# A change to a kernel

A Trainium2 kernel in raw Bass. Each change is traced through the code before it is run; then its result is given, and at the end why.

## The inputs

From the reference program:

~~~python
kernel_name = 'mk_adj_seq_d2_adj_256_106f50'
~~~

The reference program's inputs, by name, type and shape:

~~~text
x: float32 [64, 256, 256]
adj: int32 [64, 256, 256]
L0_gnn_Wq: float32 [256, 256]
L0_gnn_bq: float32 [256]
L0_gnn_Wk: float32 [256, 256]
L0_gnn_bk: float32 [256]
L0_gnn_Wv: float32 [4, 256, 256]
L0_gnn_bv: float32 [4, 256]
L0_gnn_Wo: float32 [256, 256]
L0_gnn_bo: float32 [256]
L0_gnn_W1: float32 [256, 1024]
L0_gnn_b1: float32 [1024]
L0_gnn_W2: float32 [1024, 256]
L0_gnn_b2: float32 [256]
L0_gnn_g1: float32 [256]
L0_gnn_beta1: float32 [256]
L0_gnn_g2: float32 [256]
L0_gnn_beta2: float32 [256]
L1_gnn_Wq: float32 [256, 256]
L1_gnn_Wk: float32 [256, 256]
L1_gnn_Wv: float32 [256, 256]
L1_gnn_Wffn: float32 [256, 512]
L1_gnn_g1: float32 [256]
L1_gnn_b1: float32 [256]
L1_gnn_g2: float32 [256]
L1_gnn_b2: float32 [256]
~~~

## The kernel

This version passes the check below. Parts that the changes do not touch are left out, as marked.

~~~python
import concourse.bass as bass
from concourse import mybir
from contextlib import ExitStack
G, N, D = 64, 256, 256
H = 8
DH = D // H
FF = 1024
P = 128
NT = N // P
KT = D // P
FT = FF // P
GH = P // DH
NG = H // GH
PAIRS = H // 2
CH = 2
NCH = FT // CH
STK = 3 * DH
TALL = STK + 2
SHIFT = P
# ... lines 20 to 25 stand in the diff
STAGED = 4
FIRST = 2
# ... lines 28 to 33 left out
AX = mybir.AxisListType
class Signal:
    def __init__(self, sem, per):
        self.sem, self.per = sem, per
    def at(self, graph, n=None):
        return graph * self.per + (self.per if n is None else n)
# ... lines 40 to 44 left out
def ran(graph, back):
    if Path.general:
        return False
    return not isinstance(graph, int) or 0 <= graph - back < G
def slot(h):
    return h % GH * NG + h // GH
# ... lines 51 to 61 left out
def build(nc, x, xT, adj, adjT, w):
    ctx = ExitStack()
    with ctx:
        out = w["out"]
        def sb(name, shape, dt=F32):
            return ctx.enter_context(nc.sbuf_tensor(name, shape, dt))
        def hilo(name, shape):
            return sb(name + "_hi", shape, F32R), sb(name + "_lo", shape, F32R)
        def sem(name):
            return ctx.enter_context(nc.semaphore(name))
# ... lines 72 to 81 left out
        fold_c = sb("fold_c", [P, 3, KT])
        bv0_c, b2_c, b2_n = fold_c[:, 0], fold_c[:, 1], fold_c[:, 2]
# ... lines 84 to 90 stand in the diff
        power = sb("power", [P, NT])
        eps = sb("eps", [P, NT])
        known = sb("known", [P, 1])
# ... lines 94 to 100 stand in the diff
        rel1 = sb("rel1", [P, NT, N], BF16)
        off_q = sb("off_q", [P, NT, N], BF16)
# ... lines 103 to 106 left out
        stack_r = sb("stack_r", [STK, 2, H, N], F32R)
# ... lines 108 to 110 left out
        leaky_s = sb("leaky_s", [P, SLOTS, 2, NT, N])
        adj_q = sb("adj_q", [P, NT, N], I32)
        low_r = sb("low_r", [P, PAIRS, 2, NT])
# ... lines 114 to 118 left out
        masked_p = probs1, leaky_s[:, 1:3].rearrange("p s k t n -> p (s k) t n")
# ... lines 120 to 124 left out
        act = sb("act", [P, SLOTS, CH, N])
        act_hi, act_lo = hilo("act_r", [P, SLOTS, CH, N])
# ... lines 127 to 135 left out
        rstd = sb("rstd", [P, 4, 2, NT])
        pair = [ctx.enter_context(nc.psum_tensor(f"pair{s}", [P, 2, NT, N], F32)) for s in range(4)]
# ... lines 138 to 144 stand in the diff
        ld_xt, ld_xn, ld_adj_a = sig("ld_xt", 16), sig("ld_xn", 16), sig("ld_adj_a", 16)
        ld_adj_r = sig("ld_adj_r", 16)
        xt_hi_done, xt_split = sig("xt_hi_done"), sig("xt_split")
        rel1_done, off_done = sig("rel1_done"), sig("off_done")
        q_mm, v_mm = sig("q_mm", 2), sig("v_mm", 2)
        qk_hi_done, qk_split, v_done = sig("qk_hi_done", 2), sig("qk_split", 2), sig("v_done", 2)
        stacked_a = [sig(f"stacked_a{h}", 16 * 3) for h in range(GH)]
        sa_mm, mx_a_done, amt_mm = sig("sa_mm", PAIRS), sig("mx_a_done", PAIRS), sig("amt_mm")
        ashift_hi, ashift, ashifted = sig("ashift_hi"), sig("ashift"), sig("ashifted", 32)
        sta_mm, probs_a, probs1_done = sig("sta_mm", PAIRS), sig("probs_a", PAIRS), sig("probs1_done", PAIRS)
# ... lines 155 to 158 left out
        LN_A, LN_M, LN_H, LN_O = range(4)
        ln_stats = [sig(n + "_stats", 2) for n in ln]
        ln_mv = [sig(n + "_mv", 2) for n in ln]
        ln_var = [sig(n + "_var") for n in ln]
        ln_rstd = [sig(n + "_rstd") for n in ln]
        ln_mid = [sig(n + "_mid", 2) for n in ln]
        ln_done = [sig(n + "_done", 2) for n in ln]
        x1t_mm, x1t_hi_done, x1t_split = sig("x1t_mm"), sig("x1t_hi_done"), sig("x1t_split")
        up_mm, act_done, act_hi_done, act_split = (sig("up_mm", NCH), sig("act_done", NCH),
                                                   sig("act_hi_done", NCH), sig("act_split", NCH))
        down_mm, down_part, res_m_done = sig("down_mm"), sig("down_part", NCH - 1), sig("res_m_done")
# ... lines 170 to 172 left out
        stacked_r = [sig(f"stacked_r{h}", 16 * 3) for h in range(GH)]
        sr_mm, low_done, leaky_done, low_r_done = (sig("sr_mm", PAIRS), sig("low_done", PAIRS), sig("leaky_done", PAIRS),
# ... lines 175 to 178 left out
        ffn_mm, ffn_part, x2k_done, stored = sig("ffn_mm"), sig("ffn_part"), sig("x2k_done"), sig("stored", 16)
# ... lines 180 to 187 left out
        ready = sem("ready")
# ... lines 189 to 217 left out
        def _(sp):
# ... lines 219 to 238 left out
            def body(g0, g1, g2, g3):
# ... lines 240 to 243 left out
                if g2 is not None:
                    sp.wait_ge(ashift.sem, ashift.at(g2))
                    for s in range(2):
                        sp.dma_start(stack_a[STK + s:STK + s + 1, 0, :, :].bitcast(F32),
                                     shift_a[32 * s:32 * s + H, :].bitcast(F32)).then_inc(ashifted.sem, 16)
# ... lines 249 to 265 left out
                if g0 is not None:
                    sp.wait_ge(ln_done[LN_O].sem, ln_done[LN_O].at(g0))
                    sp.dma_start(out[g0 - path.general * G].rearrange("(t p) c -> p t c", p=P), result[:]).then_inc(stored.sem, 16)
# ... lines 269 to 294 left out
            sp.wait_ge(stored.sem, stored.at(G - 1))
            sp.wait_ge(flag_ready, 1)
            found = sp.value_load(flag[0:1, 0:1], min_val=0, max_val=P)
            with sp.If(found > 0):
                path.general = True
                with sp.Fori(0, G) as i:
                    graph = i + G
                    sp.wait_ge(stored.sem, stored.before(graph))
# ... lines 303 to 306 left out
                sp.wait_ge(stored.sem, stored.at(2 * G - 1))
                path.general = False
        @block.gpsimd
        def _(pool):
            nc.gpsimd.memset(ident[:], 0.0).then_inc(pool_ready, 1)
# ... lines 312 to 314 left out
            nc.gpsimd.memset(carrier[:], 0.0).then_inc(pool_ready, 1)
# ... lines 316 to 321 left out
            def make_rstd(k, graph):
                nc.gpsimd.tensor_tensor(rstd[:, k, 0, :], mv[:, k, :, 1], eps[:], ALU.add).then_inc(ln_var[k].sem, 1)
# ... lines 324 to 332 left out
            def residual():
                for t in range(NT):
                    last = nc.gpsimd.tensor_tensor(x2k[:, t], x2[:, t], norm[:, LB2], ALU.add)
# ... lines 336 to 347 left out
            def body(g0, g1, g2, g3):
                if g1 is not None:
                    pool.wait_ge(att_hi_done.sem, att_hi_done.at(g1))
                    low(att_lo[:], att[:], att_hi[:]).then_inc(att_split.sem, 1)
                    pool.wait_ge(ln_mv[LN_A].sem, ln_mv[LN_A].at(g1))
                    make_rstd(LN_A, g1)
                    pool.wait_ge(act_hi_done.sem, act_hi_done.at(g1, 1))
                    low(act_lo[:, 0], act[:, 0], act_hi[:, 0]).then_inc(act_split.sem, 1)
                    pool.wait_ge(act_hi_done.sem, act_hi_done.at(g1, 2))
                    low(act_lo[:, 1], act[:, 1], act_hi[:, 1]).then_inc(act_split.sem, 1)
                    pool.wait_ge(act_hi_done.sem, act_hi_done.at(g1, 3))
                    low(act_lo[:, 2], act[:, 2], act_hi[:, 2]).then_inc(act_split.sem, 1)
                    pool.wait_ge(act_hi_done.sem, act_hi_done.at(g1))
                    low(act_lo[:, 0], act[:, 0], act_hi[:, 0]).then_inc(act_split.sem, 1)
                if g3 is not None:
# ... lines 363 to 371 stand in the diff
                    make_rstd(LN_M, g1)
                if g2 is not None:
                    pool.wait_ge(probs_a.sem, probs_a.at(g2, 1))
                    pool.wait_ge(rel1_done.sem, rel1_done.at(g2))
                    masked(0).then_inc(probs1_done.sem, 1)
# ... lines 377 to 383 stand in the diff
                    pool.wait_ge(probs_a.sem, probs_a.at(g2, 3))
                    masked(2).then_inc(probs1_done.sem, 1)
                    pool.wait_ge(probs_a.sem, probs_a.at(g2))
# ... lines 387 to 389 left out
                if g0 is not None:
                    pool.wait_ge(ln_mv[LN_O].sem, ln_mv[LN_O].at(g0))
                    make_rstd(LN_O, g0)
# ... lines 393 to 395 left out
            with pool.If(found > 0):
                path.general = True
                with pool.Fori(0, G) as i:
                    graph = i + G
                    pool.wait_ge(stored.sem, stored.before(graph))
# ... lines 401 to 406 left out
        def _(act_e):
# ... lines 408 to 417 left out
            nc.scalar.activation(b2_n, b2_c, ACT.Copy, scale=-1.0).then_inc(f_neg, 1)
# ... lines 419 to 423 left out
            def low(p, b):
                return nc.scalar.activation(leaky_s[:, p % SLOTS], pair[b][:], ACT.Copy, scale=ALPHA)
            def exp_rows(p):
# ... lines 427 to 433 stand in the diff
                for m in range(NG):
                    last = nc.scalar.activation(qk_hi[:, t, m], bank(b)[:, m], ACT.Identity, bias=col[:, m:m + 1])
                return last
            def gelu(c, b):
                for f in range(CH):
                    t = CH * c + f
                    last = nc.scalar.activation(act[:, c % SLOTS, f], bank(b)[:, f], ACT.Gelu, bias=b1_c[:, t:t + 1])
                return last
            def exp_cols(p, b):
                g, q = p // 2, p % 2
                return nc.scalar.activation(probs[:, g, 2 * q:2 * q + 2], pair[b][:], ACT.Exp, scale=SCALE)
            def body(g0, g1, g2, g3):
                if g0 is not None:
                    act_e.wait_ge(sr_mm.sem, sr_mm.at(g0))
                    low(3, B_RR[3]).then_inc(low_done.sem, 1)
                if g1 is not None:
                    act_e.wait_ge(up_mm.sem, up_mm.at(g1, 1))
                    gelu(0, B_UP[0]).then_inc(act_done.sem, 1)
                    act_e.wait_ge(up_mm.sem, up_mm.at(g1, 2))
                    gelu(1, B_UP[1]).then_inc(act_done.sem, 1)
                    act_e.wait_ge(up_mm.sem, up_mm.at(g1, 3))
                    gelu(2, B_UP[2]).then_inc(act_done.sem, 1)
                if g0 is not None:
                    act_e.wait_ge(turned_mm.sem, turned_mm.at(g0, 2))
                    copy(probs[:, :, 1], pair[B_TN[1]][:]).then_inc(probs_r.sem, 1)
                if g1 is not None:
                    act_e.wait_ge(act_split.sem, act_split.at(g1, 1))
# ... lines 461 to 467 stand in the diff
                    act_e.wait_ge(turned_mm.sem, turned_mm.at(g0, 3))
                    copy(probs[:, :, 2], pair[B_TN[2]][:]).then_inc(probs_r.sem, 1)
                    act_e.wait_ge(turned_mm.sem, turned_mm.at(g0))
                    copy(probs[:, :, 3], pair[B_TN[3]][:]).then_inc(probs_r.sem, 1)
                    act_e.wait_ge(pvr_mm.sem, pvr_mm.at(g0))
                    copy(att[:], bank(B_RV)).then_inc(att_r_done.sem, 1)
                if g2 is not None:
                    act_e.wait_ge(sta_mm.sem, sta_mm.at(g2, 1))
                    exp_cols(0, B_AC[0]).then_inc(probs_a.sem, 1)
                    act_e.wait_ge(sta_mm.sem, sta_mm.at(g2, 2))
                    exp_cols(1, B_AC[1]).then_inc(probs_a.sem, 1)
                if g1 is not None:
                    act_e.wait_ge(x2t_mm.sem, x2t_mm.at(g1))
                    copy(x2t_hi[:], bank(B_X2T)).then_inc(x2t_hi_done.sem, 1)
                if g2 is not None:
                    act_e.wait_ge(sta_mm.sem, sta_mm.at(g2, 3))
                    exp_cols(2, B_AC[2]).then_inc(probs_a.sem, 1)
                    act_e.wait_ge(sta_mm.sem, sta_mm.at(g2))
                    exp_cols(3, B_AC[3]).then_inc(probs_a.sem, 1)
                if g1 is not None:
                    act_e.wait_ge(rq_mm.sem, rq_mm.at(g1, 1))
                    copy(qk_hi[:, 0], bank(B_LQ)).then_inc(rqk_hi_done.sem, 1)
                    act_e.wait_ge(rq_mm.sem, rq_mm.at(g1))
                    copy(qk_hi[:, 1], bank(B_LK)).then_inc(rqk_hi_done.sem, 1)
                if g0 is not None:
                    act_e.wait_ge(n1t_mm.sem, n1t_mm.at(g0))
                    copy(n1t_hi[:], bank(B_N1T)).then_inc(n1t_hi_done.sem, 1)
                if g1 is not None:
                    act_e.wait_ge(rv_mm.sem, rv_mm.at(g1))
                    copy(v_r[:], bank(B_LV)).then_inc(rv_done.sem, 1)
                    act_e.wait_ge(sr_mm.sem, sr_mm.at(g1, 1))
                    low(0, B_RR[0]).then_inc(low_done.sem, 1)
# ... lines 500 to 510 stand in the diff
                    exp_rows(0).then_inc(exp_r_done.sem, 1)
                    act_e.wait_ge(low_r_done.sem, low_r_done.at(g1, 2))
# ... lines 513 to 516 left out
                if g1 is not None:
                    act_e.wait_ge(turned_mm.sem, turned_mm.at(g1, 1))
                    copy(probs[:, :, 0], pair[B_TN[0]][:]).then_inc(probs_r.sem, 1)
                    low(2, B_RR[2]).then_inc(low_done.sem, 1)
                if g3 is not None:
                    act_e.wait_ge(q_mm.sem, q_mm.at(g3))
# ... lines 523 to 532 left out
            with act_e.If(found > 0):
                path.general = True
                with act_e.Fori(0, G) as i:
                    graph = i + G
                    act_e.wait_ge(stored.sem, stored.before(graph))
# ... lines 538 to 540 left out
                    body(graph, None, None, None)
                path.general = False
# ... lines 543 to 549 stand in the diff
                nc.vector.tensor_copy(selr[32 * r:32 * r + 32, :], ident[0:32, c0:c0 + H]).then_inc(ready, 1)
            nc.vector.tensor_copy(stack_a[STK:TALL, 1].rearrange("p h n -> p (h n)"),
                                  ones[STK:TALL, 0:1].broadcast_to([TALL - STK, H * N])).then_inc(ready, 1)
# ... lines 553 to 557 left out
            def other_weights():
                dve.wait_ge(late_loaded, 16 * N_LATE)
                dve.wait_ge(f_done, 2)
                nc.vector.tensor_tensor(norm[:, E1], norm[:, E1], b2_row, ALU.add).then_inc(bias_done, 1)
                nc.vector.tensor_tensor(bias_f[:, 2 * D:], bias_f[:, 2 * D:], wo_row, ALU.add).then_inc(bias_done, 1)
# ... lines 563 to 565 left out
                nc.vector.tensor_tensor(bias_r[32:33, D:], bias_f[:, 2 * D:], bias_r[0:1, D:], ALU.subtract).then_inc(bias_done, 1)
                weights(FIRST_W, STAGES + FIRST_W)
# ... lines 568 to 578 stand in the diff
                                        W["wv"][0][:, :, r * D:(r + 1) * D], ALU.subtract).then_inc(ready, 1)
            def last_weights():
# ... lines 581 to 593 left out
            def statistics(k, src, graph):
# ... lines 595 to 597 left out
                nc.vector.tensor_copy(carrier[:, 0:1], carrier[:, 1:2])
                for t in range(NT):
                    nc.vector.bn_aggr(mv[:, k, t], stats[:, k, t]).then_inc(ln_mv[k].sem, 1)
            def centre(k, src, gain, dst):
                for t in range(NT):
                    nc.vector.scalar_tensor_tensor(dst[:, t], src[:, t], mv[:, k, t, 0:1], norm[:, gain], ALU.subtract,
                                                          ALU.mult).then_inc(ln_mid[k].sem, 1)
            def rescale(k, dst, offset):
                for t in range(NT):
                    nc.vector.scalar_tensor_tensor(dst[:, t], dst[:, t], rstd[:, k, 1, t:t + 1], offset(t),
                                                   ALU.mult, ALU.add).then_inc(ln_done[k].sem, 1)
            def further_terms(attn):
                i = attn - G
                dve.wait_ge(probs1_done.sem, probs1_done.at(attn))
                for k in range(TERMS):
# ... lines 613 to 628 left out
                    else:
# ... lines 630 to 638 left out
                        nc.vector.scalar_tensor_tensor(rel1[:], adj_a[:], 3, rel1[:], ALU.is_gt, ALU.add
                                                       ).then_inc(x_masked.sem, 1)
                dve.wait_ge(x_pv.sem, x_pv.at(i))
# ... lines 642 to 650 stand in the diff
            def biased_low(t, b, col):
                for m in range(NG):
                    last = nc.vector.scalar_tensor_tensor(qk_lo[:, t, m], bank(b)[:, m], col[:, m:m + 1],
                                                          qk_hi[:, t, m], ALU.add, ALU.subtract)
# ... lines 655 to 660 left out
            def body(g0, g1, g2, g3):
# ... lines 662 to 667 left out
                if g1 is not None:
                    dve.wait_ge(down_mm.sem, down_mm.at(g1))
                    nc.vector.tensor_tensor(res[:], bank(B_DN), x1[:], ALU.add).then_inc(res_m_done.sem, 1)
                    dve.wait_ge(res_m_done.sem, res_m_done.at(g1))
                    statistics(LN_M, res, g1)
                if g2 is not None:
# ... lines 674 to 691 stand in the diff
                if g1 is not None:
                    dve.wait_ge(x2t_hi_done.sem, x2t_hi_done.at(g1))
                    lo_part(x2t_lo, B_X2T, x2t_hi).then_inc(x2t_split.sem, 1)
                    dve.wait_ge(ld_adj_r.sem, ld_adj_r.at(g1))
                    nc.vector.tensor_scalar(off_q[:], adj_q[:], 0, NEG, ALU.is_le, ALU.mult).then_inc(off_done.sem, 1)
                if g0 is not None:
                    dve.wait_ge(ln_mv[LN_H].sem, ln_mv[LN_H].at(g0))
                    centre(LN_H, n1, LG1, n1)
                if g2 is not None and not path.general:
                    dve.wait_ge(rel1_done.sem, rel1_done.at(g2))
                    nc.vector.scalar_tensor_tensor(adj_a[:], adj_a[:], 0, rel1[:], ALU.is_equal, ALU.add,
                                                   accum_out=known[:]).then_inc(known_done.sem, 1)
                if g0 is not None:
                    dve.wait_ge(ln_mid[LN_H].sem, ln_mid[LN_H].at(g0))
                    dve.wait_ge(ln_rstd[LN_H].sem, ln_rstd[LN_H].at(g0))
                    rescale(LN_H, n1, row(LB1))
                if g1 is not None:
                    dve.wait_ge(rqk_hi_done.sem, rqk_hi_done.at(g1, 1))
                    nc.vector.tensor_tensor(qk_lo[:, 0], bank(B_LQ), qk_hi[:, 0], ALU.subtract).then_inc(rqk_split.sem, 1)
                    dve.wait_ge(rqk_hi_done.sem, rqk_hi_done.at(g1))
                    nc.vector.tensor_tensor(qk_lo[:, 1], bank(B_LK), qk_hi[:, 1], ALU.subtract).then_inc(rqk_split.sem, 1)
                if g0 is not None:
                    dve.wait_ge(n1t_hi_done.sem, n1t_hi_done.at(g0))
                    lo_part(n1t_lo, B_N1T, n1t_hi).then_inc(n1t_split.sem, 1)
# ... lines 716 to 720 left out
                if g0 is not None:
                    dve.wait_ge(ffn_mm.sem, ffn_mm.at(g0))
                    statistics(LN_O, bank(B_FFN), g0)
                    dve.wait_ge(ln_mv[LN_O].sem, ln_mv[LN_O].at(g0))
                    centre(LN_O, bank(B_FFN), LG2, result)
                if g1 is not None:
                    dve.wait_ge(low_done.sem, low_done.at(g1, 1))
                    leaky(0, B_RR[0]).then_inc(leaky_done.sem, 1)
                if g2 is not None:
                    dve.wait_ge(pv1_mm.sem, pv1_mm.at(g2))
                    dve.wait_ge(rden_a.sem, rden_a.at(g2))
                    nc.vector.tensor_tensor(att[:], bank(B_AO), att[:], ALU.mult).then_inc(att_a.sem, 1)
                    dve.wait_ge(att_a.sem, att_a.at(g2))
# ... lines 734 to 744 stand in the diff
                    nc.vector.tensor_tensor(res[:], bank(B_WO), xn[:], ALU.add).then_inc(res_a_done.sem, 1)
                    dve.wait_ge(res_a_done.sem, res_a_done.at(g2))
# ... lines 747 to 750 left out
                if g2 is not None:
                    dve.wait_ge(ln_mv[LN_A].sem, ln_mv[LN_A].at(g2))
                    centre(LN_A, res, G1, x1)
                    dve.wait_ge(ln_mid[LN_A].sem, ln_mid[LN_A].at(g2))
                    dve.wait_ge(ln_rstd[LN_A].sem, ln_rstd[LN_A].at(g2))
                    rescale(LN_A, x1, row(E1))
                if g1 is not None:
                    dve.wait_ge(low_done.sem, low_done.at(g1, 3))
                    leaky(2, B_RR[2]).then_inc(leaky_done.sem, 1)
# ... lines 760 to 764 left out
                    biased_low(1, B_K, bk_c).then_inc(qk_split.sem, 1)
                if g1 is not None:
# ... lines 767 to 773 stand in the diff
                    rescale(LN_O, result, lambda t: x2k[:, t])
                if g2 is not None:
                    dve.wait_ge(act_done.sem, act_done.at(g2, 1))
# ... lines 777 to 783 stand in the diff
                    dve.wait_ge(act_done.sem, act_done.at(g2, 3))
                    nc.vector.tensor_copy(act_hi[:, 2], act[:, 2]).then_inc(act_hi_done.sem, 1)
                if g3 is not None:
# ... lines 787 to 793 left out
                        weights(STAGES + FIRST_W, n_pieces - 4)
# ... lines 795 to 802 stand in the diff
                if g3 is not None:
# ... lines 804 to 808 left out
                    shift(bank(B_AMT)[0:H, 0, :], shift_a, g3, ashift_hi, ashift)
# ... lines 810 to 817 left out
            with dve.If(found > 0):
                path.general = True
                with dve.Fori(0, G) as i:
                    graph = i + G
                    dve.wait_ge(stored.sem, stored.before(graph))
# ... lines 823 to 828 left out
        def _(pe):
            mm = nc.tensor.matmul
            def products(dst, lhs, rhs, depth, start=True, stop=True, skip=False):
                steps = [(i, j, t) for i, j in ((0, 0), (0, 1), (1, 0)) for t in range(depth)]
                for n, (i, j, t) in enumerate(steps):
                    last = mm(dst, lhs(i, t), rhs(j, t), start=start and n == 0, stop=stop and n == len(steps) - 1,
                              skip_group_check=skip)
                return last
            def add_bias(dst, row, skip=False):
                return mm(dst, onesr[:], row, start=False, stop=True, skip_group_check=skip)
            def cols(pair, m):
                return lambda i, t: pair[i][:, t, m * P:(m + 1) * P]
            def whole(pair):
                return lambda j, t: pair[j][:, t, :]
            def transposed(b, src):
                for k in range(KT):
                    for t in range(NT):
                        last = nc.tensor.transpose(bank(b)[:, k, t * P:(t + 1) * P], src[:, t, k * P:(k + 1) * P], ident[:])
# ... lines 847 to 851 left out
            def values(b, g, v, pr, first, stop):
                for t in range(NT):
                    for h in range(GH):
                        last = mm(bank(b)[h * DH:(h + 1) * DH, g, :], v(t, g * GH + h), pr(h, t),
                                  start=first and t == 0, stop=stop and t == NT - 1, skip_group_check=True)
                return last
            def plain(g):
# ... lines 859 to 870 stand in the diff
                    for t in range(NT):
                        for c in range(NT):
                            last = nc.tensor.transpose(pair[b][:, k, c, t * P:(t + 1) * P],
                                                       leaky_s[:, p % SLOTS, k, t, c * P:(c + 1) * P], ident[:])
# ... lines 875 to 900 left out
            def down(c):
# ... lines 902 to 907 left out
                last.then_inc(down_mm.sem if c == NCH - 1 else down_part.sem, 1)
# ... lines 909 to 921 left out
            def maxima_turned(b):
                for t in range(NT):
                    last = nc.tensor.transpose(bank(b)[0:H, 0, t * P:(t + 1) * P], mx_a[:, t, :], ident[:])
                return last
            def half_ffn(xts, k0, first):
                for t in range(NT):
                    last = products(bank(B_FFN)[:, t], lambda i, k: xts[i][:, k, t * P:(t + 1) * P],
# ... lines 929 to 934 left out
            def further_values(graph):
# ... lines 936 to 938 left out
                for k in range(TERMS):
                    if k < 2:
                        pe.wait_ge(x_ready.sem, x_ready.at(i, 2 * k + 2))
                        for t in range(NT):
                            products(bank(B_X)[:, t], lambda a, c: parts[a][:, c, t * P:(t + 1) * P],
                                     lambda a, c: wx[a][:, 0, c, :], KT, stop=False)
                            last = mm(bank(B_X)[:, t], selr[:, 0:1].broadcast_to([SHIFT, P]), x_shift[:],
# ... lines 946 to 948 left out
                    for g in range(NG):
# ... lines 950 to 956 stand in the diff
            pe.wait_ge(f_neg, 1)
            wo_f, w1_f = staged(FOLD_W[0], pieces[FOLD_W[0]][0]), [staged(i, pieces[i][0]) for i in FOLD_W[1:]]
            mm(bank(B_X)[:, 0, 0:FT], ident[:], b1_c, start=True, stop=False, skip_group_check=True)
            for m in range(FT):
                for k in range(KT):
                    mm(bank(B_X)[:, 0, m:m + 1], w1_f[k][:, 0, m * P:(m + 1) * P], b2_n[:, k:k + 1],
                       start=False, stop=k == KT - 1, skip_group_check=True)
            for k in range(KT):
                last = mm(bank(B_X)[0:1, 1], bv0_c[:, k:k + 1], wo_f[:, k], start=k == 0, stop=k == KT - 1, skip_group_check=True)
            last.then_inc(f_mm, 1)
            pe.wait_ge(f_done, 2)
            pe.wait_ge(w_split, FIRST_W)
# ... lines 969 to 993 stand in the diff
                        pe.wait_ge(res_a_done.sem, res_a_done.at(g1 + 1))
                    pe.wait_ge(exp_r_done.sem, exp_r_done.at(g1, 1))
                    turn(0, B_TN[0]).then_inc(turned_mm.sem, 1)
                if g3 is not None:
                    projection("wk", (xt_hi, xt_lo), B_K).then_inc(q_mm.sem, 1)
                    pe.wait_ge(qk_split.sem, qk_split.at(g3, 1))
                    vee(1, B_V[1]).then_inc(v_mm.sem, 1)
                if g2 is not None:
# ... lines 1002 to 1011 stand in the diff
                    up(0, B_UP[0]).then_inc(up_mm.sem, 1)
                    if ran(g2, -1):
# ... lines 1014 to 1047 stand in the diff
                    down(2)
                if g1 is not None:
                    if ran(g1, -2):
# ... lines 1051 to 1053 left out
                if g3 is not None:
                    pe.wait_ge(mx_a_done.sem, mx_a_done.at(g3))
                    maxima_turned(B_AMT).then_inc(amt_mm.sem, 1)
# ... lines 1057 to 1059 left out
                if g2 is not None:
                    pe.wait_ge(act_split.sem, act_split.at(g2))
                    down(3)
                if g1 is not None:
                    if ran(g1, -2):
                        pe.wait_ge(ashift.sem, ashift.at(g1 + 2))
                    pe.wait_ge(probs_r.sem, probs_r.at(g1))
# ... lines 1067 to 1075 stand in the diff
                    pe.wait_ge(att_r_done.sem, att_r_done.at(g1))
                    transposed(B_HN, att).then_inc(hn_mm.sem, 1)
                if g2 is not None:
                    pe.wait_ge(ln_done[LN_M].sem, ln_done[LN_M].at(g2))
                    transposed(B_X2T, x2).then_inc(x2t_mm.sem, 1)
# ... lines 1081 to 1089 stand in the diff
                    score_cols(3, B_AC[3]).then_inc(sta_mm.sem, 1)
                if g2 is not None:
                    if ran(g2, -1):
                        pe.wait_ge(probs_a.sem, probs_a.at(g2 + 1, 3))
                    pe.wait_ge(x2t_split.sem, x2t_split.at(g2))
                    projection("lq", (x2t_hi, x2t_lo), B_LQ).then_inc(rq_mm.sem, 1)
                    projection("lk", (x2t_hi, x2t_lo), B_LK).then_inc(rq_mm.sem, 1)
                if g1 is not None:
                    if ran(g1, -2):
                        pe.wait_ge(probs_a.sem, probs_a.at(g1 + 2))
                    pe.wait_ge(ln_done[LN_H].sem, ln_done[LN_H].at(g1))
                    transposed(B_N1T, n1).then_inc(n1t_mm.sem, 1)
                if g3 is not None:
                    pe.wait_ge(probs_a.sem, probs_a.at(g3))
# ... lines 1104 to 1106 left out
                    half_ffn((n1t_hi, n1t_lo), 0, False).then_inc(ffn_mm.sem, 1)
                if g2 is not None:
# ... lines 1109 to 1115 stand in the diff
                    pe.wait_ge(probs1_done.sem, probs1_done.at(g3))
                    one(1).then_inc(pv1_mm.sem, 1)
# ... lines 1118 to 1121 left out
            mm(bank(0)[0:1, 0, 0:1], bad[:], ones[:, 0:1], start=True, stop=True).then_inc(bad_mm, 1)
            pe.wait_ge(flag_ready, 1)
            found = pe.value_load(flag[0:1, 0:1], min_val=0, max_val=P)
            with pe.If(found > 0):
                path.general = True
                with pe.Fori(0, G) as i:
                    graph = i + G
                    pe.wait_ge(stored.sem, stored.before(graph))
# ... lines 1130 to 1159 left out
~~~

## The check

Each version is built for the chip and then run in the instruction-level simulator with its race detector on. The run must end, and the outputs must be finite and agree with the reference within bounds. A version can fail by a data race, a semaphore race, a deadlock, NaN or inf, wrong values, a read of memory that it has not written, or a refusal by the build. The simulator fills memory that was never written with NaN and refuses most reads of bytes that still belong to an earlier tile. The race detector takes semaphore waits and drains, with what follows from them, as order. Queue order serves between TensorE's matmuls and transposes, except in the row-tile case below; on another engine it does not order a compute instruction's write after an earlier compute instruction's read, whatever the distance. It also counts as data races, when nothing orders them, two engines on one PSUM bank and 32-partition quadrant, reads included; two matmuls from different row tiles of one tiling mode into one bank and quadrant; and two Pool instructions in which different Q7 cores both read or both write the same 16 partitions, the cores being counted from each operand's start partition. A wait on an engine's compute instruction covers its earlier compute instructions. Most reads of SBUF or PSUM bytes last written under another tensor's name are refused, padding included.

## Change 1, to the kernel above

~~~diff
--- before.py
+++ after.py
@@ -20,6 +20,7 @@
 SLOTS = 3
 EPS = 1e-5
 NEG = -9e15
+FAR = 3e38
 ALPHA = 0.2
 SCALE = float(DH) ** -0.5
 TERMS = 3
@@ -84,7 +85,6 @@
         norm = sb("norm", [P, 8, D])
         G1, E1, G2, E2, LG1, LB1, LG2, LB2 = range(8)
         ident = sb("ident", [P, P])
-        identb = sb("identb", [P, P], BF16)
         ones = sb("ones", [P, P])
         onesr = sb("onesr", [SHIFT, P], F32R)
         selr = sb("selr", [SHIFT, H], F32R)
@@ -94,7 +94,7 @@
         lowest = sb("lowest", [P, 1])
         bad = sb("bad", [P, 1])
         flag = sb("flag", [1, 1], I32)
-        carrier = sb("carrier", [P, 2])
+        carrier = sb("carrier", [P, 2 + PAIRS])
         xt = sb("xt", [P, KT, N])
         xn = sb("xn", [P, NT, D])
         adj_a = sb("adj_a", [P, NT, N], I32)
@@ -138,7 +138,7 @@
         def bank(b):
             return pair[b // 2][:, b % 2]
         B_AO, B_ADEN, B_Q, B_K, B_WO, B_X1T, B_RV, B_HN = 2, 6, 7, 6, 1, 4, 4, 2
-        B_DN, B_N1T, B_FFN, B_AMT, B_X2T, B_LQ, B_LK, B_LV = 1, 1, 3, 4, 1, 4, 7, 7
+        B_N1T, B_DN, B_FFN, B_AMT, B_X2T, B_LQ, B_LK, B_LV = 1, 1, 3, 4, 1, 4, 7, 7
         B_X = 0
         B_V, B_UP = (5, 7), (4, 6, 1, 5)
         B_RR, B_TN, B_AR, B_AC = (0, 2, 1, 0), (0, 1, 1, 3), (3, 1, 2, 3), (2, 3, 2, 0)
@@ -363,9 +363,9 @@
                     pool.wait_ge(xt_hi_done.sem, xt_hi_done.at(g3))
                     low(xt_lo[:], xt[:], xt_hi[:]).then_inc(xt_split.sem, 1)
                 if g0 is not None:
-                    pool.wait_ge(ln_done[LN_M].sem, ln_done[LN_M].at(g0))
                     if ran(g0, 1):
                         pool.wait_ge(ln_done[LN_O].sem, ln_done[LN_O].at(g0 - 1))
+                    pool.wait_ge(ln_done[LN_M].sem, ln_done[LN_M].at(g0))
                     residual().then_inc(x2k_done.sem, 1)
                 if g1 is not None:
                     pool.wait_ge(ln_mv[LN_M].sem, ln_mv[LN_M].at(g1))
@@ -377,7 +377,6 @@
                 if g0 is not None:
                     pool.wait_ge(ln_mv[LN_H].sem, ln_mv[LN_H].at(g0))
                     make_rstd(LN_H, g0)
-                    pool.wait_ge(ln_done[LN_H].sem, ln_done[LN_H].at(g0))
                 if g2 is not None:
                     pool.wait_ge(probs_a.sem, probs_a.at(g2, 2))
                     masked(1).then_inc(probs1_done.sem, 1)
@@ -427,7 +426,7 @@
                 for k in range(2):
                     for t in range(NT):
                         last = nc.scalar.activation(leaky_s[:, p % SLOTS, k, t], leaky_s[:, p % SLOTS, k, t], ACT.Exp,
-                                                    bias=low_r[:, p, k, t:t + 1],
+                                                    scale=-1.0, bias=low_r[:, p, k, t:t + 1],
                                                     accum_out=den_r[:, t, k * GH + p:k * GH + p + 1])
                 return last
             def biased(t, b, col):
@@ -461,7 +460,6 @@
                     act_e.wait_ge(up_mm.sem, up_mm.at(g1))
                     gelu(3, B_UP[3]).then_inc(act_done.sem, 1)
                 if g0 is not None:
-                    act_e.wait_ge(low_r_done.sem, low_r_done.at(g0, 3))
                     exp_rows(2).then_inc(exp_r_done.sem, 1)
                     act_e.wait_ge(low_r_done.sem, low_r_done.at(g0))
                     exp_rows(3).then_inc(exp_r_done.sem, 1)
@@ -500,11 +498,10 @@
                     act_e.wait_ge(sr_mm.sem, sr_mm.at(g1, 2))
                     low(1, B_RR[1]).then_inc(low_done.sem, 1)
                 if g3 is not None:
-                    act_e.wait_ge(q_mm.sem, q_mm.at(g3, 1))
                     if ran(g3, 2):
                         act_e.wait_ge(stacked_r[2].sem, stacked_r[2].at(g3 - 2))
-                    if ran(g3, 2):
                         act_e.wait_ge(stacked_r[3].sem, stacked_r[3].at(g3 - 2))
+                    act_e.wait_ge(q_mm.sem, q_mm.at(g3, 1))
                     biased(0, B_Q, bq_c).then_inc(qk_hi_done.sem, 1)
                 if g1 is not None:
                     act_e.wait_ge(low_r_done.sem, low_r_done.at(g1, 1))
@@ -543,7 +540,6 @@
         @block.vector
         def _(dve):
             dve.wait_ge(pool_ready, 9)
-            nc.vector.tensor_copy(identb[:], ident[:]).then_inc(ready, 1)
             nc.vector.tensor_copy(onesr[:], ones[0:SHIFT, :]).then_inc(ready, 1)
             for r in range(4):
                 c0 = 0 if r < 2 else 32
@@ -568,11 +564,11 @@
             dve.wait_ge(c_loaded, 16 * N_CONST)
             nc.vector.tensor_tensor(bias_f[:, D:2 * D], bias_f[:, D:2 * D], bias_f[:, 0:D], ALU.subtract).then_inc(ready, 1)
             nc.vector.tensor_tensor(v_w[:, 1], v_w[:, 1], v_w[:, 0], ALU.subtract).then_inc(ready, 1)
-            dve.wait_ge(ready, 9)
+            dve.wait_ge(ready, 8)
             nc.vector.tensor_copy(bias_r[0:1, 0:D], bias_f[:, D:2 * D]).then_inc(ready, 1)
             for r in range(2):
                 nc.vector.tensor_copy(W["wv"][0][:, :, r * D:(r + 1) * D], v_w[:, r]).then_inc(ready, 1)
-            dve.wait_ge(ready, 12)
+            dve.wait_ge(ready, 11)
             nc.vector.tensor_tensor(bias_r[32:33, 0:D], bias_f[:, D:2 * D], bias_r[0:1, 0:D], ALU.subtract).then_inc(ready, 1)
             for r in range(2):
                 nc.vector.tensor_tensor(W["wv"][1][:, :, r * D:(r + 1) * D], v_w[:, r],
@@ -642,9 +638,15 @@
             def row(r):
                 return lambda t: norm[:, r]
             def leaky(p, b):
-                return nc.vector.tensor_tensor(leaky_s[:, p % SLOTS], pair[b][:], leaky_s[:, p % SLOTS], ALU.max)
-            def lowest_row(p):
-                return nc.vector.tensor_reduce(low_r[:, p], leaky_s[:, p % SLOTS], AX.X, ALU.max, negate=True)
+                return nc.vector.tensor_tensor(pair[b][:], pair[b][:], leaky_s[:, p % SLOTS], ALU.max)
+            def lowest_row(p, b):
+                nc.vector.tensor_copy(carrier[:, 2 + p:3 + p], carrier[:, 1:2])
+                for k in range(2):
+                    for t in range(NT):
+                        last = nc.vector.tensor_tensor_reduce(leaky_s[:, p % SLOTS, k, t], pair[b][:, k, t], off_q[:, t],
+                                                              op0=ALU.add, op1=ALU.min, scale=-1.0, scalar=FAR,
+                                                              accum_out=low_r[:, p, k, t:t + 1])
+                return last
             def maximum(p, b):
                 return nc.vector.tensor_reduce(mx_a[:, :, p * NG:(p + 1) * NG].rearrange("p t h -> p h t"), pair[b][:],
                                                AX.X, ALU.max)
@@ -674,18 +676,18 @@
                     dve.wait_ge(ld_adj_a.sem, ld_adj_a.at(g2))
                     nc.vector.tensor_scalar(rel1[:], adj_a[:], 1, None, ALU.is_equal).then_inc(rel1_done.sem, 1)
                 if g1 is not None:
-                    dve.wait_ge(ln_mv[LN_M].sem, ln_mv[LN_M].at(g1))
                     if ran(g1, 1):
                         dve.wait_ge(x2k_done.sem, x2k_done.at(g1 - 1))
+                    dve.wait_ge(ln_mv[LN_M].sem, ln_mv[LN_M].at(g1))
                     centre(LN_M, res, G2, x2)
                     dve.wait_ge(ln_mid[LN_M].sem, ln_mid[LN_M].at(g1))
                     dve.wait_ge(ln_rstd[LN_M].sem, ln_rstd[LN_M].at(g1))
                     rescale(LN_M, x2, row(E2))
                 if g0 is not None:
+                    if ran(g0, 1):
+                        dve.wait_ge(stored.sem, stored.at(g0 - 1))
                     dve.wait_ge(hn_mm.sem, hn_mm.at(g0))
                     dve.wait_ge(rden_done.sem, rden_done.at(g0))
-                    if ran(g0, 1):
-                        dve.wait_ge(stored.sem, stored.at(g0 - 1))
                     per_head(B_HN).then_inc(heads_r.sem, 1)
                     dve.wait_ge(heads_r.sem, heads_r.at(g0))
                     statistics(LN_H, n1, g0)
@@ -734,11 +736,11 @@
                     nc.vector.tensor_copy(att_hi[:], att[:]).then_inc(att_hi_done.sem, 1)
                 if g1 is not None:
                     dve.wait_ge(leaky_done.sem, leaky_done.at(g1, 1))
-                    lowest_row(0).then_inc(low_r_done.sem, 1)
+                    lowest_row(0, B_RR[0]).then_inc(low_r_done.sem, 1)
                     dve.wait_ge(low_done.sem, low_done.at(g1, 2))
                     leaky(1, B_RR[1]).then_inc(leaky_done.sem, 1)
                     dve.wait_ge(leaky_done.sem, leaky_done.at(g1, 2))
-                    lowest_row(1).then_inc(low_r_done.sem, 1)
+                    lowest_row(1, B_RR[1]).then_inc(low_r_done.sem, 1)
                 if g2 is not None:
                     dve.wait_ge(ld_xn.sem, ld_xn.at(g2))
                     dve.wait_ge(wo_mm.sem, wo_mm.at(g2))
@@ -767,7 +769,7 @@
                     dve.wait_ge(low_done.sem, low_done.at(g1))
                     leaky(3, B_RR[3]).then_inc(leaky_done.sem, 1)
                     dve.wait_ge(leaky_done.sem, leaky_done.at(g1, 3))
-                    lowest_row(2).then_inc(low_r_done.sem, 1)
+                    lowest_row(2, B_RR[2]).then_inc(low_r_done.sem, 1)
                 if g0 is not None:
                     dve.wait_ge(ln_mid[LN_O].sem, ln_mid[LN_O].at(g0))
                     dve.wait_ge(ln_rstd[LN_O].sem, ln_rstd[LN_O].at(g0))
@@ -777,7 +779,7 @@
                     nc.vector.tensor_copy(act_hi[:, 0], act[:, 0]).then_inc(act_hi_done.sem, 1)
                 if g1 is not None:
                     dve.wait_ge(leaky_done.sem, leaky_done.at(g1))
-                    lowest_row(3).then_inc(low_r_done.sem, 1)
+                    lowest_row(3, B_RR[3]).then_inc(low_r_done.sem, 1)
                 if g2 is not None:
                     dve.wait_ge(act_done.sem, act_done.at(g2, 2))
                     nc.vector.tensor_copy(act_hi[:, 1], act[:, 1]).then_inc(act_hi_done.sem, 1)
@@ -795,8 +797,8 @@
                     dve.wait_ge(sa_mm.sem, sa_mm.at(g3, 3))
                     maximum(2, B_AR[2]).then_inc(mx_a_done.sem, 1)
                 if g2 is not None:
+                    dve.wait_ge(down_part.sem, down_part.at(g2, 1))
                     dve.wait_ge(act_done.sem, act_done.at(g2))
-                    dve.wait_ge(down_part.sem, down_part.at(g2, 1))
                     nc.vector.tensor_copy(act_hi[:, 0], act[:, 0]).then_inc(act_hi_done.sem, 1)
                 if g2 is not None and not path.general:
                     nc.vector.tensor_tensor(lowest[:], lowest[:], known[:], ALU.min).then_inc(lowest_done.sem, 1)
@@ -859,12 +861,11 @@
                 return lambda h, t: probs[:, g, h, t]
             def rows_sum(b, g):
                 return values(b, g, lambda t, h: ones[:, 0:DH], plain(g), g == 0, True)
-            def masked_rows(p, b):
+            def second_rows(p, b):
                 for k, h in enumerate((p, p + GH)):
                     for t in range(NT):
-                        mm(pair[b][:, k, t], stack_r[:, 0, slot(h), t * P:(t + 1) * P], stack_r[:, 1, slot(h), :],
-                           start=t == 0, stop=False, skip_group_check=True)
-                    last = mm(pair[b][:, k], identb[:], off_q[:], start=False, stop=True, skip_group_check=True)
+                        last = mm(pair[b][:, k, t], stack_r[:, 0, slot(h), t * P:(t + 1) * P], stack_r[:, 1, slot(h), :],
+                                  start=t == 0, stop=True, skip_group_check=True)
                 return last
             def turn(p, b):
                 for k in range(2):
@@ -950,7 +951,7 @@
                         pe.wait_ge(x_probs.sem, x_probs.at(i, k * NG + g + 1))
                         values(B_AO, g, lambda t, h: v_r[:, t, h * DH:(h + 1) * DH], lambda h, t: probs1[:, h, t],
                                False, True).then_inc(x_pv.sem, 1)
-            pe.wait_ge(ready, 15)
+            pe.wait_ge(ready, 14)
             for i in FOLD_W:
                 pe.wait_ge(w_loaded[i % STAGES], 16 * (i // STAGES + 1))
             pe.wait_ge(f_loaded, 16 * N_FOLD)
@@ -969,25 +970,27 @@
             def body(g0, g1, g2, g3):
                 if g1 is not None:
                     pe.wait_ge(stacked_r[1].sem, stacked_r[1].at(g1))
-                    masked_rows(1, B_RR[1]).then_inc(sr_mm.sem, 1)
-                if g3 is not None:
-                    pe.wait_ge(xt_split.sem, xt_split.at(g3))
+                    second_rows(1, B_RR[1]).then_inc(sr_mm.sem, 1)
+                if g3 is not None:
                     if ran(g3, 2):
                         pe.wait_ge(rv_done.sem, rv_done.at(g3 - 2))
+                    pe.wait_ge(xt_split.sem, xt_split.at(g3))
                     projection("wq", (xt_hi, xt_lo), B_Q).then_inc(q_mm.sem, 1)
                 if g1 is not None:
+                    if ran(g1, 1):
+                        pe.wait_ge(ln_mid[LN_O].sem, ln_mid[LN_O].at(g1 - 1))
                     if ran(g1, -1):
                         pe.wait_ge(att_a.sem, att_a.at(g1 + 1))
                     pe.wait_ge(stacked_r[2].sem, stacked_r[2].at(g1))
-                    if ran(g1, 1):
-                        pe.wait_ge(ln_mid[LN_O].sem, ln_mid[LN_O].at(g1 - 1))
-                    masked_rows(2, B_RR[2]).then_inc(sr_mm.sem, 1)
-                if g2 is not None:
+                    second_rows(2, B_RR[2]).then_inc(sr_mm.sem, 1)
+                if g2 is not None:
+                    if ran(g2, 1):
+                        pe.wait_ge(low_r_done.sem, low_r_done.at(g2 - 1, 1))
                     pe.wait_ge(att_split.sem, att_split.at(g2))
                     out_projection(B_WO).then_inc(wo_mm.sem, 1)
                 if g3 is not None:
                     if ran(g3, 2):
-                        pe.wait_ge(leaky_done.sem, leaky_done.at(g3 - 2, 2))
+                        pe.wait_ge(low_r_done.sem, low_r_done.at(g3 - 2, 2))
                     vee(0, B_V[0]).then_inc(v_mm.sem, 1)
                 if g1 is not None:
                     if ran(g1, -1):
@@ -1002,10 +1005,10 @@
                     pe.wait_ge(ln_done[LN_A].sem, ln_done[LN_A].at(g2))
                     transposed(B_X1T, x1).then_inc(x1t_mm.sem, 1)
                 if g1 is not None:
+                    pe.wait_ge(stacked_r[3].sem, stacked_r[3].at(g1))
                     pe.wait_ge(probs_r.sem, probs_r.at(g1, 1))
-                    pe.wait_ge(stacked_r[3].sem, stacked_r[3].at(g1))
-                    masked_rows(3, B_RR[3]).then_inc(sr_mm.sem, 1)
-                    pe.wait_ge(leaky_done.sem, leaky_done.at(g1, 3))
+                    second_rows(3, B_RR[3]).then_inc(sr_mm.sem, 1)
+                    pe.wait_ge(low_r_done.sem, low_r_done.at(g1, 3))
                     turn(1, B_TN[1]).then_inc(turned_mm.sem, 1)
                 if g2 is not None:
                     pe.wait_ge(x1t_split.sem, x1t_split.at(g2))
@@ -1014,34 +1017,34 @@
                         pe.wait_ge(qk_split.sem, qk_split.at(g2 + 1))
                     up(1, B_UP[1]).then_inc(up_mm.sem, 1)
                     if ran(g2, 1):
-                        pe.wait_ge(leaky_done.sem, leaky_done.at(g2 - 1))
+                        pe.wait_ge(low_r_done.sem, low_r_done.at(g2 - 1))
                     up(2, B_UP[2]).then_inc(up_mm.sem, 1)
                     up(3, B_UP[3]).then_inc(up_mm.sem, 1)
                 if g3 is not None:
+                    if ran(g3, 1):
+                        pe.wait_ge(act_done.sem, act_done.at(g3 - 1, 2))
                     pe.wait_ge(stacked_a[0].sem, stacked_a[0].at(g3))
                     pe.wait_ge(v_done.sem, v_done.at(g3))
-                    if ran(g3, 1):
-                        pe.wait_ge(act_done.sem, act_done.at(g3 - 1, 2))
                     score_rows(0, B_AR[0]).then_inc(sa_mm.sem, 1)
                 if g2 is not None:
+                    pe.wait_ge(act_split.sem, act_split.at(g2, 1))
                     pe.wait_ge(act_done.sem, act_done.at(g2, 3))
-                    pe.wait_ge(act_split.sem, act_split.at(g2, 1))
                     down(0)
                 if g3 is not None:
-                    pe.wait_ge(stacked_a[1].sem, stacked_a[1].at(g3))
                     if ran(g3, 2):
                         pe.wait_ge(probs_r.sem, probs_r.at(g3 - 2, 2))
+                    pe.wait_ge(stacked_a[1].sem, stacked_a[1].at(g3))
                     score_rows(1, B_AR[1]).then_inc(sa_mm.sem, 1)
-                    pe.wait_ge(stacked_a[2].sem, stacked_a[2].at(g3))
                     if ran(g3, 1):
                         pe.wait_ge(act_done.sem, act_done.at(g3 - 1))
+                    pe.wait_ge(stacked_a[2].sem, stacked_a[2].at(g3))
                     score_rows(2, B_AR[2]).then_inc(sa_mm.sem, 1)
                 if g2 is not None:
                     pe.wait_ge(act_split.sem, act_split.at(g2, 2))
                     down(1)
                 if g3 is not None:
+                    pe.wait_ge(stacked_a[3].sem, stacked_a[3].at(g3))
                     pe.wait_ge(mx_a_done.sem, mx_a_done.at(g3, 1))
-                    pe.wait_ge(stacked_a[3].sem, stacked_a[3].at(g3))
                     score_rows(3, B_AR[3]).then_inc(sa_mm.sem, 1)
                 if g2 is not None:
                     pe.wait_ge(act_split.sem, act_split.at(g2, 3))
@@ -1067,9 +1070,9 @@
                     row_values(B_RV).then_inc(pvr_mm.sem, 1)
                     half_ffn((x2t_hi, x2t_lo), KT, True).then_inc(ffn_part.sem, 1)
                 if g3 is not None:
-                    pe.wait_ge(ashifted.sem, ashifted.at(g3))
                     if ran(g3, 2):
                         pe.wait_ge(att_r_done.sem, att_r_done.at(g3 - 2))
+                    pe.wait_ge(ashifted.sem, ashifted.at(g3))
                     score_cols(0, B_AC[0]).then_inc(sta_mm.sem, 1)
                     score_cols(1, B_AC[1]).then_inc(sta_mm.sem, 1)
                 if g1 is not None:
@@ -1081,9 +1084,9 @@
                 if g3 is not None:
                     pe.wait_ge(probs_a.sem, probs_a.at(g3, 1))
                     score_cols(2, B_AC[2]).then_inc(sta_mm.sem, 1)
-                    pe.wait_ge(probs_a.sem, probs_a.at(g3, 2))
                     if ran(g3, 2):
                         pe.wait_ge(heads_r.sem, heads_r.at(g3 - 2))
+                    pe.wait_ge(probs_a.sem, probs_a.at(g3, 2))
                     both(0).then_inc(pva_mm.sem, 1)
                     if ran(g3, 1):
                         pe.wait_ge(x2t_split.sem, x2t_split.at(g3 - 1))
@@ -1109,7 +1112,7 @@
                     pe.wait_ge(rqk_split.sem, rqk_split.at(g2))
                     row_products(B_LV, (x2t_hi, x2t_lo), "lv").then_inc(rv_mm.sem, 1)
                     pe.wait_ge(stacked_r[0].sem, stacked_r[0].at(g2))
-                    masked_rows(0, B_RR[0]).then_inc(sr_mm.sem, 1)
+                    second_rows(0, B_RR[0]).then_inc(sr_mm.sem, 1)
                 if g3 is not None:
                     pe.wait_ge(probs1_done.sem, probs1_done.at(g3, 2))
                     one(0).then_inc(pv1_mm.sem, 1)
~~~

### Trace

1. Hunks in order.
 - `FAR = 3e38` is added. `identb` is dropped. `carrier` grows to `[P, 2 + PAIRS]`.
 - `B_N1T, B_DN` swap names; both stay 1.
 - Pool: two waits swap before `residual`; the wait on `ln_done[LN_H]` after `make_rstd(LN_H, g0)` goes.
 - ACT: `exp_rows` gets `scale=-1.0`; the wait `low_r_done.at(g0, 3)` before `exp_rows(2)` goes; waits before `biased(0...)` move.
 - DVE: the `identb` copy goes and the `ready` thresholds fall by one. `leaky` writes `pair[b]`. `lowest_row` becomes a carrier copy plus four `tensor_tensor_reduce` with `off_q`. Other waits move.
 - PE: `masked_rows` becomes `second_rows` without the `identb` matmul. Waits on `leaky_done` become `low_r_done`, one is new before `out_projection`, and `ready` 15 becomes 14.

2. `ready` count. `onesr` gives 1, four `selr` copies 5, `stack_a` 6, `bias_f` 7, `v_w` 8, which meets `dve.wait_ge(ready, 8)`. `bias_r` hi and two `wv` copies give 11. `bias_r` lo and two `wv` lows give 14, which meets PE's 14. All printed increments are DVE's. A use in an unprinted line cannot be judged.

3. Arithmetic. Let m be leaky(s). The reduce writes -(m + off) to `leaky_s` and min over the row, starting from 3e38, to `low_r`, so `low_r` = -max(m + off). ACT computes exp(-1·leaky_s + low_r) = exp(m + off - max). Unmasked `off_q` is 0, so nothing is lost there. Masked entries near -9e15 give 0. In a fully masked row fp32 spacing near 9e15 is 2^29, so every entry is equal and the row is uniform, as with the earlier form. No infinity arises.

4. Operands. `leaky` has one PSUM input and one SBUF input and an fp32 PSUM output; the Trainium skill's PSUM page allows at most one PSUM tensor input and asks for 4-byte VectorE writes. The reduce reads one PSUM input and bf16 `off_q` in SBUF. All start at partition 0. Space changes by a few hundred bytes, downward. The new carrier columns are only written; the source `carrier[:, 1:2]` is set by Pool's `memset(carrier[:], 0.0)`, behind `pool_ready`.

5. `second_rows`: `pair[b][:, k]` is 2·256·4 = 2048 bytes, one bank. t=0 with start clears that bank's bits, and t=1 without start finds them clear and overwrites, so stale VectorE data in PSUM does not leak in. This is the accumulation rule in the Trainium skill's PSUM page.

6. Does DVE order itself? `lowest_row(0)` follows `leaky_done.at(g1, 1)`, (1) follows 2, (2) follows 3, (3) follows 4. These cover both the PSUM write and `leaky`'s earlier read of the `leaky_s` slot now overwritten. They also cover the earlier `off_q` write in that body. `low_r_done` is raised once per pair by the last reduce, four per graph.

7. Is `off_q` rewritten too early for graph g+1? DVE's next body first waits `down_mm.at(g1)`. PE ran `up(2...)` for that graph after `low_r_done.at(g2 - 1)`, so all four reads for the earlier graph are finished. In the general path each iteration waits `stored`.

8. Pair 0 (banks 0, 1), p=0. The next PE writer is `out_projection(B_WO)` in bank 1, now behind `low_r_done.at(g2 - 1, 1)`. `turn(0)` waits `exp_r_done.at(g1, 1)`. Could that new wait deadlock? On DVE, `lowest_row(0)` comes before `wait_ge(wo_mm...)` and needs only `leaky(0)`, whose inputs come from the previous PE body's `second_rows(0)`. The att work ahead of it needs `pv1_mm`, also from that body. No cycle.

9. Pair 2 (banks 4, 5), p=1. PE's `vee(0, 5)` waits `low_r_done.at(g3 - 2, 2)`; bank 4's `transposed(B_X1T...)` comes after it. In a drain body without g3, `ln_done[LN_A].at(g2)` is a later DVE instruction than `lowest_row(1)`, so it covers it. DVE reaches `lowest_row(1)` before waiting on `wo_mm`, hence no cycle.

10. Pair 1 (banks 2, 3), p=2. Between `second_rows(2)` and `turn(1)` PE writes banks 1, 5, 6, 7, 4 and pair 0 only. `turn(1)` waits `low_r_done.at(g1, 3)`. That needs `leaky(3)`, hence ACT `low(3)`, hence `second_rows(3)`, issued just ahead of the wait. It closes without a loop.

11. Pair 0 again, p=3. `second_rows(3)` waits `probs_r.at(g1, 1)`, after `turn(0)` was copied out; `res_a_done` earlier covers bank 1. The next writer is `up(2)` in bank 1, behind `low_r_done.at(g2 - 1)`. On DVE `lowest_row(3)` sits after `act_done.at(g2, 1)`, which needs only `up(0)`, issued earlier. The LN_O rescale before it needs Pool's `make_rstd(LN_O, g0)`, whose printed waits are `probs_a.at(g2)` and `ln_mv[LN_O]`, neither behind `up(2)`. No cycle.

12. Is `exp_rows(2)` now unordered with `lowest_row(2)`? ACT earlier waits `turned_mm.at(g0, 2)`. PE raised that with `turn(1)`, issued after `low_r_done.at(g1, 3)` for the same graph. The order is carried through PE. `exp_rows(3)` keeps its own wait.

13. `leaky_s` slot 0 is refilled by `low(3)` after `sr_mm.at(g0)`, which follows `turn(0)` on PE, which follows `exp_rows(0)` and `lowest_row(0)`. The `low` reads of each pair precede `leaky`'s write through `low_done`, so ACT and DVE do not share a bank there.

14. Pool's removed `ln_done[LN_H]` wait: does the next `make_rstd(LN_H)` overwrite `rstd` while DVE rescales? It waits `ln_mv[LN_H].at(g0)` of the next graph, a DVE instruction after the old rescale, so no. `masked(1)` keeps `probs_a.at(g2, 2)`, and that exponential follows `score_cols` on PE, queued after the previous graph's `one(1)`; the `probs1` reuse is ordered. The body of `masked` is left out.

15. Moved waits all stay in front of the same instruction, so the set required is unchanged. The rewritten carrier columns are a body apart, with waits on later DVE results between.

16. No fault found. The riskiest new access is DVE's extra PSUM read in `lowest_row(3)` against `up(2)` in bank 1, closed by `pe.wait_ge(low_r_done.sem, low_r_done.at(g2 - 1))`. The residual risk lies in unprinted `ready` users and the reduce's builder form. The forecast is a pass.

Verdict before the run: it passes the check (chance of passing: 83 in 100).

### Result

The version passed the check.

## Why change 1 passed

A near version failed with a data race:

~~~text
RaceCondition: Single-core race (core 0)
WRITE(carrier) without proper synchronization with prior op WRITE(carrier) which is DVE instruction #6837, but this WRITE is only synchronized with DVE instructions through #6836.
Prior Instruction I-2607 : DVE TensorCopy wait:S[leaky_done]>=255 out=[dt.float32@carrier_set:[[2, 128], [1, 1]]] in=[dt.float32@carrier_set+1:[[2, 128], [1, 1]]] 
Current Instruction I-2617 : DVE TensorCopy wait:S[leaky_done]>=256 out=[dt.float32@carrier_set:[[2, 128], [1, 1]]] in=[dt.float32@carrier_set+1:[[2, 128], [1, 1]]] 
~~~

From that version to this one:

~~~diff
--- before.py
+++ after.py
@@ -95,5 +95,5 @@
         bad = sb("bad", [P, 1])
         flag = sb("flag", [1, 1], I32)
-        carrier = sb("carrier", [P, 2])
+        carrier = sb("carrier", [P, 2 + PAIRS])
         xt = sb("xt", [P, KT, N])
         xn = sb("xn", [P, NT, D])
@@ -641,5 +641,5 @@
                 return nc.vector.tensor_tensor(pair[b][:], pair[b][:], leaky_s[:, p % SLOTS], ALU.max)
             def lowest_row(p, b):
-                nc.vector.tensor_copy(carrier[:, 0:1], carrier[:, 1:2])
+                nc.vector.tensor_copy(carrier[:, 2 + p:3 + p], carrier[:, 1:2])
                 for k in range(2):
                     for t in range(NT):
~~~

The place that broke in the near version is the small copy that opens `lowest_row`. It runs four times per graph on DVE, and each copy waits only on `leaky_done`.

In the near version every copy wrote `carrier[:, 0:1]`. The message prints two of them, waiting for 255 and 256. With four increments per graph, these are 63·4 + 3 and 64·4, so they are `lowest_row(2, ...)` and `lowest_row(3, ...)` of graph 63. The message numbers the first copy #6837; the code issues `leaky(3, ...)` immediately before it, so that is likely #6836. The wait for 256 is met by `leaky(3, ...)` and reaches no further than #6836, which leaves the earlier copy unordered. The deciding rule comes from the message and the check: on DVE a second write to the same bytes needs a wait or an explicit drain that covers the first.

This version widens `carrier` to `[P, 2 + PAIRS]` and writes `carrier[:, 2 + p:3 + p]`, so the four copies fill columns 2 to 5 separately. A column is rewritten only one graph later. That copy waits for the new graph's `leaky_done`, raised by a `leaky` issued after the old copy, so the wait covers it. The two versions differ in those lines alone.

The trace in hindsight. The forecast was right. Step 15 holds the deciding fact, "The rewritten carrier columns are a body apart", but in one clause. It does not compare the four copies within one graph, and step 4 says of them only that they take space, are only written and have a source column that is set. Step 16 names `lowest_row(3)` against `up(2)` as the riskiest access, while the near run broke on the carrier copies.

Step 7 calls `down_mm` the first wait of the DVE body although the lines before it are left out; its order argument does not need that word. Step 2 left unprinted `ready` users open, step 14 the body of `masked`, and step 16 the reduce's builder form. The pass settles these for the build and the simulator; a chip was not run.

To carry over. When a helper called several times per graph on VectorE begins with a write to a scratch column, check that a wait or an explicit drain before each call covers the previous call's scratch write, or that each call has its own column and a wait or an explicit drain covers the old write when the column is rewritten one graph later.
